# Attention phase: query blocks interleaved in pairs, with table-driven steps for query loads, output projection, accumulation and gating

A Trainium2 kernel in Tile, reviewed for correctness before it was run.

## The reference

~~~python
import numpy as np
import jax
import jax.numpy as jnp
def _softmax(x, axis=-1):
    return jax.nn.softmax(x, axis=axis)
def _gelu(x):
    return jax.nn.gelu(x, approximate=True)
def _silu(x):
    return jax.nn.silu(x)
def _sigmoid(x):
    return jax.nn.sigmoid(x)
def _layernorm(x, axis=-1, eps=1e-05):
    m = jnp.mean(x, axis=axis, keepdims=True)
    v = jnp.var(x, axis=axis, keepdims=True)
    return (x - m) / jnp.sqrt(v + eps)
def _scatter_add(tgt, idx, src, axis=0):
    return tgt.at[idx].add(src)
def _segment_sum(src, seg, n):
    return jax.ops.segment_sum(src, seg, n)
kernel_name = 'mk_recurrent_d1_jaxref_r8_622ddb'
def setup_inputs(seed: int=0):
    np.random.seed(seed)
    _w = jnp.asarray
    def _L0_attn_setup():
        import jax, jax.numpy as jnp
        import numpy as np
        import math
        B, S, DM = (1, 256, 512)
        H, HKV, HD = (32, 8, 128)
        EPS = 1e-06
        NEG_INF = -1e+30
        def _alibi_slopes(n_heads: int) -> np.ndarray:
            start = 2 ** (-2 ** (-(math.log2(n_heads) - 3)))
            return np.array([start * start ** i for i in range(n_heads)], dtype=np.float32)
        def _rmsnorm(t, w):
            tf = t.astype(jnp.float32)
            inv = jax.lax.rsqrt(jnp.mean(tf * tf, axis=-1, keepdims=True) + EPS)
            return (tf * inv * w).astype(t.dtype)
        key = jax.random.key(seed)
        ks = jax.random.split(key, 5)
        std = 0.02
        return {'x': jax.random.normal(ks[0], (B, S, DM), dtype=jnp.float32), 'Wq': jax.random.normal(ks[1], (H * HD, DM), dtype=jnp.float32) * std, 'Wk': jax.random.normal(ks[2], (HKV * HD, DM), dtype=jnp.float32) * std, 'Wv': jax.random.normal(ks[3], (HKV * HD, DM), dtype=jnp.float32) * std, 'Wo': jax.random.normal(ks[4], (H * HD, DM), dtype=jnp.float32).T * (std / math.sqrt(2 * 32)), 'q_norm_w': jnp.ones((HD,), dtype=jnp.float32), 'k_norm_w': jnp.ones((HD,), dtype=jnp.float32)}
    _L0_attn_in = _L0_attn_setup()
    def _L0_ffn_setup():
        import jax, jax.numpy as jnp
        import numpy as np
        GROUP_SIZE = 128
        def dequantize(imatrix, scales, zeros, group_size, out_dtype):
            rs = jnp.repeat(scales, group_size, axis=0)
            rz = jnp.repeat(zeros, group_size, axis=0)
            return ((imatrix.astype(rs.dtype) - rz.astype(rs.dtype)) * rs).astype(out_dtype)
        key = jax.random.key(seed)
        ks = jax.random.split(key, 10)
        H, I, G = (512, 1792, GROUP_SIZE)
        B, S = (4, 256)
        x = jax.random.normal(ks[0], (B, S, H), dtype=jnp.float32)
        gate_w = jax.random.randint(ks[1], (H, I), 0, 16, dtype=jnp.int32)
        gate_z = jax.random.randint(ks[2], (H // G, I), 0, 16, dtype=jnp.int32)
        gate_s = jax.random.uniform(ks[3], (H // G, I), dtype=jnp.float32) * 0.01
        up_w = jax.random.randint(ks[4], (H, I), 0, 16, dtype=jnp.int32)
        up_z = jax.random.randint(ks[5], (H // G, I), 0, 16, dtype=jnp.int32)
        up_s = jax.random.uniform(ks[6], (H // G, I), dtype=jnp.float32) * 0.01
        down_w = jax.random.randint(ks[7], (I, H), 0, 16, dtype=jnp.int32)
        down_z = jax.random.randint(ks[8], (I // G, H), 0, 16, dtype=jnp.int32)
        down_s = jax.random.uniform(ks[9], (I // G, H), dtype=jnp.float32) * 0.01
        return {'x': x, 'gate_w': gate_w, 'gate_z': gate_z, 'gate_s': gate_s, 'up_w': up_w, 'up_z': up_z, 'up_s': up_s, 'down_w': down_w, 'down_z': down_z, 'down_s': down_s}
    _L0_ffn_in = _L0_ffn_setup()
    _d = {'L0_attn_x': _L0_attn_in['x'], 'L0_attn_Wq': _L0_attn_in['Wq'], 'L0_attn_Wk': _L0_attn_in['Wk'], 'L0_attn_Wv': _L0_attn_in['Wv'], 'L0_attn_Wo': _L0_attn_in['Wo'], 'L0_attn_q_norm_w': _L0_attn_in['q_norm_w'], 'L0_attn_k_norm_w': _L0_attn_in['k_norm_w'], 'L0_ffn_gate_w': _L0_ffn_in['gate_w'], 'L0_ffn_gate_z': _L0_ffn_in['gate_z'], 'L0_ffn_gate_s': _L0_ffn_in['gate_s'], 'L0_ffn_up_w': _L0_ffn_in['up_w'], 'L0_ffn_up_z': _L0_ffn_in['up_z'], 'L0_ffn_up_s': _L0_ffn_in['up_s'], 'L0_ffn_down_w': _L0_ffn_in['down_w'], 'L0_ffn_down_z': _L0_ffn_in['down_z'], 'L0_ffn_down_s': _L0_ffn_in['down_s']}
    _x0 = _d['L0_attn_x']
    _d['L0_attn_x'] = jax.random.normal(jax.random.fold_in(jax.random.key(seed), 1), (1, 1024, 512), dtype=_x0.dtype)
    del _x0
    return _d
def reference(L0_attn_x, L0_attn_Wq, L0_attn_Wk, L0_attn_Wv, L0_attn_Wo, L0_attn_q_norm_w, L0_attn_k_norm_w, L0_ffn_gate_w, L0_ffn_gate_z, L0_ffn_gate_s, L0_ffn_up_w, L0_ffn_up_z, L0_ffn_up_s, L0_ffn_down_w, L0_ffn_down_z, L0_ffn_down_s):
    def _L0_attn_ref(x, Wq, Wk, Wv, Wo, q_norm_w, k_norm_w):
        import jax, jax.numpy as jnp
        import numpy as np
        import math
        B, S, DM = (1, 256, 512)
        H, HKV, HD = (32, 8, 128)
        EPS = 1e-06
        NEG_INF = -1e+30
        def _alibi_slopes(n_heads: int) -> np.ndarray:
            start = 2 ** (-2 ** (-(math.log2(n_heads) - 3)))
            return np.array([start * start ** i for i in range(n_heads)], dtype=np.float32)
        def _rmsnorm(t, w):
            tf = t.astype(jnp.float32)
            inv = jax.lax.rsqrt(jnp.mean(tf * tf, axis=-1, keepdims=True) + EPS)
            return (tf * inv * w).astype(t.dtype)
        b, s, _ = x.shape
        G = H // HKV
        q = (x @ Wq.T).reshape(b, s, H, HD).transpose(0, 2, 1, 3)
        k = (x @ Wk.T).reshape(b, s, HKV, HD).transpose(0, 2, 1, 3)
        v = (x @ Wv.T).reshape(b, s, HKV, HD).transpose(0, 2, 1, 3)
        q = _rmsnorm(q, q_norm_w)
        k = _rmsnorm(k, k_norm_w)
        qg = q.reshape(b, HKV, G, s, HD)
        scores = jnp.einsum('bkgqd,bksd->bkgqs', qg, k) / math.sqrt(HD)
        slopes = jnp.asarray(_alibi_slopes(H)).reshape(HKV, G)
        pos = jnp.arange(s, dtype=jnp.float32)
        rel = pos[None, :] - pos[:, None]
        bias = jnp.where(rel > 0, NEG_INF, slopes[:, :, None, None] * rel)
        attn = jax.nn.softmax(scores + bias[None], axis=-1)
        out = jnp.einsum('bkgqs,bksd->bkgqd', attn, v)
        out = out.reshape(b, H, s, HD).transpose(0, 2, 1, 3).reshape(b, s, H * HD)
        return out @ Wo.T
    def _L0_ffn_ref(x, gate_w, gate_z, gate_s, up_w, up_z, up_s, down_w, down_z, down_s):
        import jax, jax.numpy as jnp
        import numpy as np
        GROUP_SIZE = 128
        def dequantize(imatrix, scales, zeros, group_size, out_dtype):
            rs = jnp.repeat(scales, group_size, axis=0)
            rz = jnp.repeat(zeros, group_size, axis=0)
            return ((imatrix.astype(rs.dtype) - rz.astype(rs.dtype)) * rs).astype(out_dtype)
        dt = x.dtype
        gate_proj = dequantize(gate_w, gate_s, gate_z, GROUP_SIZE, dt)
        up_proj = dequantize(up_w, up_s, up_z, GROUP_SIZE, dt)
        down_proj = dequantize(down_w, down_s, down_z, GROUP_SIZE, dt)
        gate = jax.nn.silu(jnp.dot(x, gate_proj))
        up = jnp.dot(x, up_proj)
        return jnp.dot(gate * up, down_proj)
    x = L0_attn_x
    xn = _layernorm(x, axis=-1)
    s = _L0_attn_ref(xn, L0_attn_Wq, L0_attn_Wk, L0_attn_Wv, L0_attn_Wo, L0_attn_q_norm_w, L0_attn_k_norm_w)
    g = _silu(_L0_ffn_ref(xn, L0_ffn_gate_w, L0_ffn_gate_z, L0_ffn_gate_s, L0_ffn_up_w, L0_ffn_up_z, L0_ffn_up_s, L0_ffn_down_w, L0_ffn_down_z, L0_ffn_down_s))
    x = x + s * g
    return x
_drawn_inputs = setup_inputs
def setup_inputs(seed=0):
    import zlib
    import numpy as np
    out = dict(_drawn_inputs(seed))
    spreads = {'L0_attn_q_norm_w': (1.0, 0.6), 'L0_attn_k_norm_w': (1.0, 0.6)}
    factors = {'L0_attn_Wq': 8.0,
     'L0_attn_Wk': 8.0,
     'L0_attn_Wv': 5.924,
     'L0_attn_Wo': 5.873,
     'L0_ffn_gate_s': 8.0,
     'L0_ffn_up_s': 8.0,
     'L0_ffn_down_s': 8.0}
    for name, (base, spread) in spreads.items():
        noise = np.random.default_rng([zlib.crc32(name.encode()), seed]).standard_normal(out[name].shape)
        drawn = base * np.exp(spread * noise) if base else spread * noise
        out[name] = jnp.asarray(drawn.astype(out[name].dtype))
    for name, factor in factors.items():
        out[name] = (out[name] * factor).astype(out[name].dtype)
    return out
~~~

## The kernel before

This version passed the check below.

Parts that the change does not touch are left out, as marked.

~~~python
import math
from contextlib import ExitStack
import numpy as np
import concourse.bass as bass
import concourse.tile as tile
from concourse import mybir
from concourse.masks import make_identity
from concourse._compat import with_exitstack
F32 = mybir.dt.float32
F32R = mybir.dt.float32r
F16 = mybir.dt.float16
BF16 = mybir.dt.bfloat16
I32 = mybir.dt.int32
AF = mybir.ActivationFunctionType
ALU = mybir.AluOpType
AX = mybir.AxisListType
PSUM = bass.MemoryType.PSUM
DRAM = bass.MemoryType.DRAM
P = 128
S = 1024
DM = 512
H = 32
HKV = 8
NH = 4
HD = 128
FF = 1792
NI = FF // P
NT = S // P
HT = NT // 2
KT = DM // P
WARM = 40
QB = 256
NQT = QB // P
MAGIC = 0x5F3759DF
Q_SCALE = 2.0**11
P_SCALE = 2.0**14
V_SCALE = 2.0**14
X_SCALE = 2.0**4
W_SCALE = 2.0**14
FIRST_ORDER = (3, 2, 1, 0)
ORDER = (2, 3, 0, 1)
LAST_ORDER = (2, 3, 1, 0)
AV_LAG = 9
FINISH_BLOCK = 3
KEYS_BLOCK = 2
VALUES_BLOCK = 3
WO_SPLIT = 6
WO_SCALE = 8
WO_LOAD = 10
GATE_LOADS = [25, 26, 28, 30]
GATE_SUMS = [27, 28, 30, 31]
GATE_STEP = 2
PF_BUFS = 5
P16_BUFS = 5
_START = 2 ** (-(2 ** (-(math.log2(H) - 3))))
SLOPES = np.array([_START * _START**i for i in range(H)], dtype=np.float32)
STEEPER = [float(SLOPES[i]) / float(SLOPES[NH - 1]) for i in range(NH)]
@with_exitstack
def attention_gated_by_ffn_kernel(ctx, tc, x, gu_w, gu_z, gu_s, dn_w, dn_z, dn_s, wq, wkv, wo, qnw, knw, out):
    nc = tc.nc
    ve, se, ge, te, sp = nc.vector, nc.scalar, nc.gpsimd, nc.tensor, nc.sync
    const = ctx.enter_context(tc.tile_pool(name="const", bufs=1))
    dram = ctx.enter_context(tc.tile_pool(name="scratch", bufs=1, space=DRAM))
    psum = []
    def ps2(name):
        return psum[0].tile([P, 2, 512], F32, tag="s", name=name)
    def ps1(tag, name):
        return psum[0].tile([P, 512], F32, tag=tag, name=name)
    def rsqrt_seed(v, y):
        ve.tensor_scalar(y.bitcast(I32), v.bitcast(I32), 1, None, ALU.logical_shift_right)
        ve.tensor_scalar(y.bitcast(I32), y.bitcast(I32), -1, MAGIC, ALU.mult, ALU.add)
    def rsqrt(pool, v, y, name, meanwhile):
        t = pool.tile([P, v.shape[1]], F32, name=f"{name}_t")
# ... lines 74 to 77 left out
        ve.tensor_tensor(t, t, y, ALU.mult)
        ve.scalar_tensor_tensor(y, t, 1.5, y, ALU.add, ALU.mult)
    def split_r(src, hi, lo, meanwhile=lambda: None):
        se.copy(hi, src)
        meanwhile()
        ve.tensor_tensor(lo, src, hi.bitcast(F32) if hi.dtype == F32R else hi, ALU.subtract)
    def mm3(ps, lhs, rhs, first, last):
        (lh, ll), (rh, rl) = lhs, rhs
        te.matmul(ps, lhsT=lh, rhs=rh, start=first, stop=False)
        te.matmul(ps, lhsT=lh, rhs=rl, start=False, stop=False)
        te.matmul(ps, lhsT=ll, rhs=rh, start=False, stop=last)
    ident = const.tile([P, P], F32, name="ident")
    make_identity(nc, ident)
    ones_bf = const.tile([P, P], BF16, name="ones_bf")
    ve.memset(ones_bf, 1.0)
    rv = const.tile([P, HKV], F32, name="rv")
    swo = const.tile([P, HKV], F32, name="swo")
    swo16 = const.tile([P, HKV], BF16, name="swo16")
    sg = const.tile([P, HKV], F32, name="sg")
    isg = const.tile([P, HKV], F32, name="isg")
    rvs = const.tile([P, HKV], F32, name="rvs")
    wn = const.tile([P, HD], F32, name="wn")
    cs = const.tile([P, NH], F32, name="cs")
    rc = const.tile([P, 1], F32, name="rc")
    eps = const.tile([P, 3 * HKV // 2, NH], F32, name="eps")
    steep = const.tile([P, NH], F32, name="steep")
    for i in range(NH):
        ve.memset(steep[:, i : i + 1], (STEEPER[i] / Q_SCALE) ** 2)
    gsT = const.tile([P, NI, 2, KT], F32, name="gsT")
    kd = [dram.tile([P, 2, NT, 2 * HD], F16, name=f"kd{i}") for i in range(HKV // 2)]
    vd = [dram.tile([P, NT, 2 * HD], F16, name=f"vd{g}") for g in range(HKV)]
    qd = [dram.tile([NT, P, 2 * NH * HD], F16, name=f"qd{g}") for g in range(HKV)]
    ald = [dram.tile([1, 2 * HD], F32, name=f"ald{i}") for i in range(HKV // 2)]
    gd = dram.tile([NT, P, DM], F32, name="gd")
    left = ExitStack()
    xp = left.enter_context(tc.tile_pool(name="xnT", bufs=1))
    xth = xp.tile([P, KT, S], F16, name="xth")
    xtl = xp.tile([P, KT, S], F16, name="xtl")
    wp = left.enter_context(tc.tile_pool(name="w", bufs=1))
    wide = ctx.enter_context(tc.tile_pool(name="wide", bufs=2, side="right"))
    ffn = ExitStack()
    fp = ffn.enter_context(tc.tile_pool(name="ffn", bufs=1, side="right"))
    h = fp.tile([P, NI, S], F32, name="h")
    gp = ffn.enter_context(tc.tile_pool(name="gu", bufs=2, side="right"))
    fpsum = ffn.enter_context(tc.tile_pool(name="ffn_psum", bufs=4, space=PSUM))
    def pair(name):
        return fpsum.tile([P, 2, 512], F32, tag="pair", name=name)
    gu_raw, gu_int = {}, {}
    z16 = gp.tile([NI, KT * 256], F16, name="z16", bufs=1)
    pick = gp.tile([NI, NI, P], F16, name="pick", bufs=1)
    def gu_zeros():
        zt = gp.tile([NI, KT, 256], I32, tag="wi", name="zt", bufs=3)
# ... lines 130 to 132 left out
    def gu_load(it):
        wi = gp.tile([P, KT, 256], I32, tag="wi", name=f"gui{it}", bufs=3)
# ... lines 135 to 140 left out
    def gu_spread(it):
        ps = pair(f"z_ps{it}")
        for k in range(2):
            te.matmul(ps[:, k, :], lhsT=pick[:, it, :], rhs=z16[:, k * 512 : k * 512 + 512], start=True, stop=True)
        gu_raw[it, "z"] = ps.rearrange("p a c -> p (a c)").rearrange("p (k c) -> p k c", k=KT)
    def gu_subtract(it, m=None):
        if it not in gu_int:
            gu_int[it] = gp.tile([P, KT, 256], F16, tag="wq", name=f"guq{it}", bufs=3)
        c = slice(0, 256) if m is None else slice(m * P, m * P + P)
        ve.tensor_tensor(gu_int[it][:, :, c], gu_raw[it][:, :, c], gu_raw[it, "z"][:, :, c], ALU.subtract)
    gu_sums, behind = {}, ([], [])
    def gu_scaled(unit, m, j, ps):
        it, tb = unit
        w = ps.shape[1]
        if j == 0:
            if tb is None or m == 0:
                tag = m if tb is None else (it + tb + 1) % 2
                two = gu_sums[unit, "tile"] = gp.tile([P, 2, S], F32, tag=("gs", "us")[tag], name=f"g{m}_{it}_{tb}")
            else:
# ... lines 160 to 164 left out
        if j % 2 == 0:
            se.activation(a, ps, AF.Copy, scale=scale)
        else:
            ve.scalar_tensor_tensor(a, ps, scale, a, ALU.mult, ALU.add)
    def gu_first(m, banks):
        two = gp.tile([P, 2, S], F32, tag=("gs", "us")[m], name=f"g{m}_first")
        parts = [two[:, 0, :512], two[:, 1, :512], two[:, 0, 512:]]
        for j, a in enumerate(parts):
            se.activation(a, banks[j], AF.Copy, scale=gsT[:, 0, m, j : j + 1])
        gu_sums[(0, 0), m, 0] = parts[0]
        def rest():
            a, b, c = parts
            ve.scalar_tensor_tensor(c, banks[3], gsT[:, 0, m, 3:4], c, ALU.mult, ALU.add)
            ge.tensor_tensor(a, a, b, ALU.add)
            ge.tensor_tensor(a, a, c, ALU.add)
        return rest
    def gu_total(unit, m):
        a = gu_sums[unit, m, 0]
        ge.tensor_tensor(a, a, gu_sums.pop((unit, m, 2)), ALU.add)
    def gu_gate(unit):
        a = gu_sums[unit, 0, 0]
        se.activation(a, a, AF.Silu)
    def gu_h(unit):
        it, tb = unit
        cols = slice(0, S) if tb is None else slice(tb * 512, tb * 512 + 512)
        engine = ge if tb is None and it % 2 else ve
        engine.tensor_tensor(h[:, it, cols], gu_sums.pop((unit, 0, 0)), gu_sums.pop((unit, 1, 0)), ALU.mult)
    def gu_finish(k):
        if behind[k]:
            (gu_gate, gu_h)[k](behind[k].pop(0))
    def gu_unit(it, tb, subtract=None, first=False, halfway=lambda: None, finish=True, meanwhile=lambda: None, total=True):
        unit = (it, tb)
        w = gu_int[it]
        rest = []
        if subtract is not None and tb is not None:
            gu_spread(subtract)
        for m in range(2):
            ws = slice(m * P, m * P + P)
            banks = {}
            for j in range(KT):
                if tb is None:
                    banks[j] = pair(f"gu_ps{it}_{m}_{j}")
                    for x in (xth, xtl):
                        for k in range(2):
                            te.matmul(
                                banks[j][:, k, :], lhsT=w[:, j, ws], rhs=x[:, j, k * 512 : k * 512 + 512], start=x is xth, stop=x is xtl
                            )
                    banks[j] = banks[j].rearrange("p a c -> p (a c)")
                else:
                    if j % 2 == 0:
                        both = pair(f"gu_ps{it}_{tb}_{m}_{j}")
                    banks[j] = both[:, j % 2, :]
                    if not (first and m == 0):
                        for x in (xth, xtl):
                            te.matmul(
                                banks[j], lhsT=w[:, j, ws], rhs=x[:, j, tb * 512 : tb * 512 + 512], start=x is xth, stop=x is xtl
                            )
                    elif j == KT - 1:
                        for c in (0, 256):
                            for x in (xth, xtl):
                                for i in range(KT):
                                    te.matmul(
                                        banks[i][:, c : c + 256], lhsT=w[:, i, ws], rhs=x[:, i, c : c + 256], start=x is xth, stop=x is xtl
                                    )
                if tb is None:
                    gu_scaled(unit, m, j, banks[j])
                elif j % 2 and not first:
                    for i in (j - 1, j):
                        gu_scaled(unit, m, i, banks[i])
# ... lines 234 to 256 left out
    mv = [const.tile([P, HT, 2], F32, name=f"mv{i}") for i in range(2)]
    rstd, xs, xn, xt_ps, st = {}, {}, {}, {}, {}
    def ln_load(t):
        if t < HT:
            xs[t] = gp.tile([P, DM], F32, tag="dsi" if t % 2 else "dzi", name=f"xs{t}")
# ... lines 262 to 265 left out
    def ln_stats(t):
        st[t] = const.tile([P, 6], F32, tag="st", name=f"st{t}", bufs=3)
# ... lines 268 to 270 left out
    def ln_rstd(half, meanwhile=lambda: None):
        var = const.tile([P, HT], F32, name=f"var{half}")
        ve.tensor_scalar(var, mv[half][:, :, 1], 1e-5, 1.0 / X_SCALE**2, ALU.add, ALU.mult)
        rstd[half] = const.tile([P, HT], F32, name=f"rstd{half}")
        rsqrt(const, var, rstd[half], f"ln{half}", meanwhile)
    def ln_norm(t):
        half, r = divmod(t, HT)
        xn[t] = gp.tile([P, DM], F32, tag="hl" if t % 2 else "hh", name=f"xn{t}", bufs=3)
        if t in (HT, HT + 1):
            if t == HT:
                shift = const.tile([P, HT], F32, name="shift")
# ... lines 282 to 345 left out
    def dn_load(it):
        if it % 2 == 0:
            wi = gp.tile([P, 2, DM], I32, tag="wi", name=f"dni{it}", bufs=3)
            sp.dma_start(wi, dn_w[it * P : (it + 2) * P, :].rearrange("(t p) c -> p t c", p=P))
            dn_raw["pair"] = (wi, wi.bitcast(F32))
        zi = gp.tile([P, DM], I32, tag="dzi", name=f"dnz{it}")
        si = gp.tile([P, DM], F32, tag="dsi", name=f"dns{it}")
        sp.dma_start(zi, dn_z[it].partition_broadcast(P))
        sp.dma_start(si, dn_s[it].partition_broadcast(P))
        dn_raw[it] = tuple(w[:, it % 2, :] for w in dn_raw["pair"]) + (zi, si)
    def dn_dequant(it, engine=ge):
        wi, wf, zi, si = dn_raw[it]
        ve.tensor_tensor(wf, wi, zi, ALU.subtract)
        engine.tensor_tensor(wf, wf, si, ALU.mult)
    def dn_split_w(it):
        if it % 2 == 0:
            wh = gp.tile([P, 2, DM], F32R, tag="wq", name=f"dnh{it}", bufs=3)
            wl = gp.tile([P, 2, DM], F32R, tag="dwl", name=f"dnl{it}")
# ... lines 364 to 366 left out
    def dn_split_h(it, tb):
        hh = gp.tile([P, 512], F32R, tag="hh", name=f"hh{it}_{tb}", bufs=3)
        hl = gp.tile([P, 512], F32R, tag="hl", name=f"hl{it}_{tb}", bufs=3)
# ... lines 370 to 372 left out
    def wo_squares_load(g):
        wo_raw[g] = gp.tile([P, NH, DM], F32, tag=("gs", "us")[g % 2], name=f"wo_sq{g}")
# ... lines 375 to 378 left out
    qwb = wp.tile([P, HD], F32, name="qwb")
    kwb = wp.tile([P, HD], F32, name="kwb")
    wm = wp.tile([P, 1], F32, name="wm")
# ... lines 382 to 393 left out
    def finish_step():
        for f in finishing.pop(clock[0], ()):
            f()
        clock[0] += 1
    def defer(steps, f):
        finishing.setdefault(clock[0] + steps, []).append(f)
    def spare(k, name):
        return ps2(name)[:, 0, :] if k else pair(name)[:, 0, :]
    class Projection:
# ... lines 403 to 407 left out
        def load(self, j):
            if j == 0:
                self.raw = wide.tile([P, KT, 512], F32, tag="wide", name=f"w{self.name}")
            sp.dma_start(self.raw[:, j], (wq if self.kind == "q" else wkv)[self.i, :, j])
        def squares(self):
            self.sa = wp.tile([P, NH], F32, tag="sa", name=f"sa_{self.name}")
            self.sb = wp.tile([P, NH], BF16, tag="sb", name=f"sb_{self.name}")
            self.sq = wp.tile([P, KT, 256], BF16, tag="sq", name=f"sq_{self.name}")
# ... lines 416 to 422 left out
        def norms(self):
# ... lines 424 to 429 left out
            self.am = wp.tile([P, NH], F32, tag="am", name=f"am_{self.name}", bufs=2)[:, :n]
# ... lines 431 to 436 left out
            if self.kind == "kv":
                self.al = wp.tile([P, 256], F32, tag="al", name=f"al{self.i}")
# ... lines 439 to 445 left out
        def factors(self):
            if self.kind == "kv":
                self.ri = wp.tile([P, 2], F32, tag="ri", name=f"ri{self.i}")
# ... lines 449 to 453 left out
        def split_head(self, i):
            if i == 0:
                self.wh = wp.tile([P, KT, 512], F16, tag="wh", name=f"wh_{self.name}", bufs=2)
                self.wl = wp.tile([P, KT, 512], F16, tag="wl", name=f"wl_{self.name}", bufs=2)
# ... lines 458 to 465 left out
        def tile(self, t):
            n, half, r = self.n, t // HT, t % HT
            if r == 0:
                self.f[half] = fq.tile([P, HT, n, HD], F32, tag="f", name=f"f_{self.name}_{half}", bufs=3)
                self.ss[half] = fq.tile([P, HT, n], F32, tag="ss", name=f"ss_{self.name}_{half}", bufs=3)
                self.jk = wp.tile([P, NH, HD], BF16, tag="jk", name=f"jk_{self.name}_{half}")
# ... lines 472 to 476 left out
            for i in range(n):
                se.activation(
                    self.jk[:, i],
                    ps[:, i * HD : (i + 1) * HD],
                    AF.Square,
                    scale=STEEPER[i] / Q_SCALE if self.kind == "q" else 1.0,
                    accum_out=self.ss[half][:, r, i : i + 1],
                )
            if self.kind == "kv":
                if t == 0:
                    self.v16 = vp16.tile([P, 2, NT, 2, HD], F16, tag="v16", name=f"v16_{self.i}")
                v16 = self.v16[:, :, t]
                vp = ps[:, 256:512].rearrange("p (g d) -> p g d", g=2)
                se.copy(v16[:, :, 0, :], vp)
                ve.tensor_tensor(v16[:, :, 1, :], vp, v16[:, :, 0, :], ALU.subtract)
# ... lines 492 to 496 left out
        def inverse(self, half):
            m = HT * self.n
            a = fq.tile([P, m], F32, tag="ms", name=f"ms_{self.name}_{half}")
            y = fq.tile([P, m], F32, tag="inv", name=f"inv_{self.name}_{half}")
            w = fq.tile([P, m], F32, tag="nwt", name=f"nwt_{self.name}_{half}")
            ve.scalar_tensor_tensor(
# ... lines 503 to 506 left out
                ALU.mult,
                ALU.add,
            )
            self.inv[half] = (y, a, w)
            if self.by_root:
                se.activation(y, a, AF.Sqrt)
            else:
                rsqrt_seed(a, y)
        def newton(self, half, first):
            y, a, w = self.inv[half]
            if first and self.by_root:
                ve.reciprocal(y, y)
            ge.tensor_tensor(w, a, y, ALU.mult)
            ge.tensor_tensor(w, w, y, ALU.mult)
            ge.tensor_scalar(w, w, -0.5, 1.5, ALU.mult, ALU.add)
            ge.tensor_tensor(y, y, w, ALU.mult)
        def normalize(self, t):
            half, r, n = t // HT, t % HT, self.n
            f = self.f[half][:, r]
            ib = self.inv[half][0][:, n * r : n * r + n].unsqueeze(2).to_broadcast([P, n, HD])
            ge.tensor_tensor(f, f, ib, ALU.mult)
        def halves(self, t):
            f = self.f[t // HT][:, t % HT]
            n = self.n
            if self.kind == "q":
                a16 = fq.tile([P, 2, n, HD], F16, tag="a16", name=f"q16_{self.i}_{t}", bufs=5)
                hi, lo = a16[:, 0], a16[:, 1]
            else:
                a16 = fq.tile([P, 2, 2, HD], F16, tag="a16", name=f"k16_{self.i}_{t}", bufs=5)
# ... lines 536 to 538 left out
            ve.tensor_tensor(lo, f, hi, ALU.subtract)
            defer(2 if self.k == len(projections) - 1 else 1, lambda: self.transposed(t, a16))
        def transposed(self, t, a16):
            tr = fq.tile([P, 2 * self.n, P], F16, tag="tr", name=f"tr_{self.name}_{t}", bufs=5)
            sp.dma_start_transpose(tr, a16.rearrange("p a g d -> p (a g d)"))
            defer(4 if self.k == len(projections) - 1 else 2, lambda: self.store(t, tr))
        def store(self, t, tr):
            if self.kind == "q":
# ... lines 547 to 549 left out
    projections = []
    for pr in range(HKV // 2):
        for kind, i in (("kv", pr), ("q", 2 * pr), ("q", 2 * pr + 1)):
            projections.append(Projection(len(projections), kind, i))
    def prepare(k, t):
        if k < len(projections):
            p = projections[k]
            if t == -1:
                p.squares()
            elif t == 1:
                p.norms()
            elif t == 2:
                p.scale()
            elif t == 6:
                p.factors()
            if 2 <= t < 2 + p.n:
                p.split_head(t - 2)
            elif p.kind == "kv" and 4 <= t < 6:
                p.split_values(t - 4)
    def down_begin():
# ... lines 570 to 572 left out
    for it in range(3, NI):
# ... lines 574 to 576 left out
        gu_unit(
            it,
            None,
            it + 1 if not last else None,
            meanwhile={NI - 2: lambda: dn_dequant(0, ve), NI - 1: down_begin}.get(it, lambda: None),
            total=not last,
        )
        if it == NI - 5:
# ... lines 585 to 594 left out
    for it in range(NI):
        for tb in range(2):
# ... lines 597 to 608 left out
            wh, wl = dn_w_hl[it]
            hh, hl = dn_h_hl.pop((it, tb))
            for i in range(4):
                c = slice(i * P, i * P + P)
                mm3(acc[tb][i], (hh[:, c], hl[:, c]), (wh, wl), it == 0, it == NI - 1)
            if tb:
                if 0 <= it - 3 < HKV:
                    wo_squares_load(it - 3)
                if 0 <= it - 5 < HKV:
                    wo_squares(it - 5)
                if it in (1, 2):
                    gu_total((NI - 1, None), it - 1)
                elif it == 3:
                    gu_finish(0)
                elif it == 4:
                    gu_finish(1)
                elif it == 5:
                    norm_weights()
                elif NI - 6 <= it < NI - 1:
                    prepare(0, 8 - NI + it)
                if it == NI - 2:
# ... lines 630 to 636 left out
    psum.append(ctx.enter_context(tc.tile_pool(name="psum", bufs=2, space=PSUM)))
    vp16 = left.enter_context(tc.tile_pool(name="values", bufs=1))
    fq = ctx.enter_context(tc.tile_pool(name="finish", bufs=2, side="right"))
    ap1 = ctx.enter_context(tc.tile_pool(name="attn1", bufs=2, side="right"))
    def queue_half(p, half):
        last = p is projections[-1]
        def due(steps, i, f):
            t = half * HT + i
            c = TILES - early + BS * (NB * (1 + t // 2) + FINISH_BLOCK) + 4 * (t % 2) if last else clock[0] + i
            finishing.setdefault(c + steps, []).append(f)
        due(0, 0, lambda: p.inverse(half))
        if p.by_root:
            due(1, 0, lambda: p.newton(half, True))
        else:
            for i in range(3):
                due((i + 1) // 2, 0, lambda i=i: p.newton(half, i == 0))
        for i in range(HT):
            t = half * HT + i
            due(4, i, lambda t=t: p.halves(t))
            due(2, i, lambda t=t: p.normalize(t))
    NB = S // QB
    blocks = [(g, qb) for g in range(HKV) for qb in (FIRST_ORDER if g == 0 else ORDER if g < HKV - 1 else LAST_ORDER)]
    units = [(g, qb, hh) for g, qb in blocks for hh in range(NH)]
    kT, vT, qT, woh, wol = {}, {}, {}, {}, {}
    trel, pT, oT, wor = {}, {}, {}, {}
    def load_keys(g):
        kT[g] = ap1.tile([P, NT, 2, P], F16, tag="kT", name=f"kT{g}")
        sp.dma_start(kT[g].rearrange("p t a k -> p t (a k)"), kd[g // 2][:, g % 2])
    def load_values(g):
        vT[g] = ap1.tile([P, NT, 2, HD], F16, tag="vT", name=f"vT{g}")
        sp.dma_start(vT[g].rearrange("p t a d -> p t (a d)"), vd[g])
    def load_queries(g, qb):
        qT[g, qb] = ap1.tile([P, NQT, 2, NH, P], F16, tag="qT", name=f"qT{g}_{qb}")
        sp.dma_start(
            qT[g, qb].rearrange("p t a g q -> p t (a g q)"), qd[g][qb * NQT : (qb + 1) * NQT].rearrange("t p c -> p t c")
        )
    def wo_factors(k):
        if k == 0:
            ve.tensor_tensor(rvs, rv, rv, ALU.mult)
            ve.tensor_tensor(swo16, rvs, swo, ALU.mult)
        elif k == 1:
            wo_ps.append(ps2("wo_ps")[:, 0, :HKV])
            te.matmul(wo_ps[0], lhsT=ones_bf, rhs=swo16, start=True, stop=True)
        else:
            ve.tensor_scalar(sg, wo_ps.pop(), 1.0 / W_SCALE**2, 1e-30, ALU.mult, ALU.max)
            rsqrt_seed(sg, sg)
            ve.reciprocal(isg, sg)
            ve.tensor_tensor(rvs, rv, sg, ALU.mult)
    def load_wo(g, i):
        wor[g, i] = late[0].tile([P, DM], F32, tag="wor", name=f"wor{g}_{i}", bufs=4)
        sp.dma_start(wor[g, i], wo[(g * NH + i) * HD : (g * NH + i + 1) * HD, :])
    def scale_wo(g, i):
        ge.tensor_scalar(wor[g, i], wor[g, i], rvs[:, g : g + 1], None, ALU.mult)
    def split_wo(g, i):
        woh[g, i] = late[0].tile([P, DM], F16, tag="woh", name=f"woh{g}_{i}", bufs=5)
        wol[g, i] = late[0].tile([P, DM], F16, tag="wol", name=f"wol{g}_{i}", bufs=5)
        raw = wor.pop((g, i))
        se.copy(woh[g, i], raw)
        ge.tensor_tensor(wol[g, i], raw, woh[g, i], ALU.subtract)
    def relative(g):
        rel = trel[g] = ap1.tile([P, S], F32, tag="trel", name=f"trel{g}")
        if g == 0:
            ge.iota(rel, pattern=[[-1, S]], base=S - P, channel_multiplier=1, allow_small_or_imprecise_dtypes=True)
            ge.affine_select(rel, rel, pattern=[[-1, S]], compare_op=ALU.is_ge, fill=1e20, base=S - P, channel_multiplier=1)
            ge.tensor_scalar(rel, rel, rc, float(SLOPES[NH - 1]), ALU.mult, ALU.mult)
        else:
            ge.tensor_scalar(rel, trel[g - 1], float(SLOPES[g * NH + NH - 1] / SLOPES[g * NH - 1]), None, ALU.mult)
    s_ps, pf, rows16, p16, av_ps, op_ps = {}, {}, {}, {}, {}, {}
    def scores(u, qt):
        g, qb, hh = units[u]
        w = (NQT * qb + qt + 1) * P
        ps = ps2(f"s{u}_{qt}").rearrange("p a c -> p (a c)")
        q = qT[g, qb][:, qt]
        for c0 in range(0, w, 512):
            c1 = min(w, c0 + 512)
            kt = kT[g][:, c0 // P : c1 // P]
            mm3(ps[:, c0:c1], (q[:, 0, hh, :], q[:, 1, hh, :]), (kt[:, :, 0, :], kt[:, :, 1, :]), True, True)
        s_ps[u, qt] = ps[:, :w]
    def exponentials(u, qt):
        ps = s_ps.pop((u, qt))
        w = ps.shape[1]
        if qt == 0:
            rows16[u] = [ap1.tile([P, NQT], F32, tag=f"row{k}", name=f"row{k}_{u}", bufs=4) for k in range(4)]
        least, total, inverse, scale = rows16[u]
        p = ap1.tile([P, S], F32, tag="pf", name=f"pf{u}_{qt}", bufs=PF_BUFS)[:, :w]
        c = slice(qt, qt + 1)
        g, qb, hh = units[u]
        ve.tensor_tensor_reduce(p, ps, trel[g][:, S - w :], cs[:, hh : hh + 1], 3e38, ALU.add, ALU.min, least[:, c])
        se.activation(p, p, AF.Exp, bias=least[:, c], scale=-1.0, accum_out=total[:, c])
        pf[u, qt] = p.rearrange("p (t k) -> p t k", k=P)
    def split_hi(u, qt):
        least, total, inverse, scale = rows16[u]
        if qt == 0:
            ve.reciprocal(inverse, total)
            se.activation(scale, inverse, AF.Copy, scale=P_SCALE)
        nk = pf[u, qt].shape[1]
        p16[u, qt] = ap1.tile([P, NT, 2, P], F16, tag="p16", name=f"p16_{u}_{qt}", bufs=P16_BUFS)[:, :nk]
        se.activation(p16[u, qt][:, :, 0, :], pf[u, qt], AF.Copy, scale=scale[:, qt : qt + 1])
    def split_lo(u, qt):
        p, h16 = pf.pop((u, qt)), p16.pop((u, qt))
        nk = p.shape[1]
        if qt == 0:
            pool, tag = (wide, "wide") if u % 4 < 2 else (late[0], "pT")
            pT[u] = pool.tile([P, NT, 2, QB], F16, tag=tag, name=f"pT{u}", bufs=2)
        hi, lo, scale = h16[:, :, 0, :], h16[:, :, 1, :], rows16[u][3][:, qt : qt + 1]
        ve.scalar_tensor_tensor(lo, p, scale, hi, ALU.mult, ALU.subtract)
        sp.dma_start_transpose(
            pT[u][:, :nk, :, qt * P : qt * P + P].rearrange("p t a q -> p (t a) q"), h16.rearrange("p t a k -> p (t a k)")
        )
    def values(u, part, between):
        g, qb, hh = units[u]
        nk = NQT * (qb + 1)
        if part == 0:
            av_ps[u] = ps1("o", f"av{u}")[:, :QB]
        ps = av_ps[u]
        per = nk // NQT
        for kt in range(part * per, part * per + per):
            if kt % per == per - 1:
                between()
            c0 = max(0, kt - NQT * qb) * P
            mm3(
                ps[:, c0:],
                (vT[g][:, kt, 0, :], vT[g][:, kt, 1, :]),
                (pT[u][:, kt, 0, c0:], pT[u][:, kt, 1, c0:]),
                kt == 0,
                kt == nk - 1,
            )
    def heads_hi(u):
        oh = late[0].tile([P, QB], F16, tag="oh", name=f"oh{u}", bufs=8)
        ol = late[0].tile([P, QB], F16, tag="ol", name=f"ol{u}", bufs=8)
        se.activation(oh, av_ps[u], AF.Copy, scale=1.0 / P_SCALE)
        oT[u] = (oh, ol)
    def heads_lo(u):
        oh, ol = oT[u]
        ve.scalar_tensor_tensor(ol, av_ps.pop(u), 1.0 / P_SCALE, oh, ALU.mult, ALU.subtract)
    nb = len(units) // NH
    def out_proj(b, i, part):
        if part == 0:
            op_ps[b, i] = last_ps[i] if b == nb - 1 else ps1("m", f"op{b}_{i}")
        oh, ol = oT[b * NH + part]
        g = blocks[b][0]
        cols = slice(i * P, i * P + P)
        mm3(op_ps[b, i], (oh[:, cols], ol[:, cols]), (woh[g, part], wol[g, part]), part == 0, part == NH - 1)
    gates = {}
    def gate_load(b):
        g, qb = blocks[b]
        gx = fq.tile([P, 2, NQT, DM], F32, tag="f", name=f"gx{qb}", bufs=3)
        t0 = qb * NQT
        sp.dma_start(gx[:, 0], gd[t0 : t0 + NQT].rearrange("t p c -> p t c"))
        sp.dma_start(gx[:, 1], x[t0 * P : (t0 + NQT) * P, :].rearrange("(t p) c -> p t c", p=P))
        gates[b] = gx
    def gate_partial(b, i):
        g, qb = blocks[b]
        gx, yt = gates[b], y_[0][:, qb * NQT + i, :]
        ge.tensor_tensor(yt, yt, gx[:, 0, i], ALU.mult)
        ge.tensor_tensor(yt, yt, gx[:, 1, i], ALU.add)
    def accumulate(b, i):
        g, qb = blocks[b]
        ps = op_ps.pop((b, i))
        t = qb * NQT + i
        yt = y_[0][:, t, :]
        undo = isg[:, g : g + 1]
        if g == 0:
            ve.tensor_scalar(yt, ps, undo, None, ALU.mult)
        elif g < HKV - 1:
            ve.scalar_tensor_tensor(yt, ps, undo, yt, ALU.mult, ALU.add)
        else:
            gt = gates[b][:, 0, i]
            ve.scalar_tensor_tensor(gt, ps, undo, gt, ALU.mult, ALU.mult)
            (ge if (b, i) == (nb - 2, NQT - 1) else ve).tensor_tensor(gt, gt, yt, ALU.add)
            sp.dma_start(out[t * P : (t + 1) * P, :], gt)
    order = [(u, qt) for u in range(len(units)) for qt in range(NQT)]
    nn, BS = len(order), NH * NQT
    late, y_ = [], []
    TILES = NT * len(projections)
    def at(n):
        return order[n] if 0 <= n < nn else None
    def step(n):
        nonlocal last_ps
        if n < nn:
            u, qt = order[n]
            g, qb, hh = units[u]
            b = u // NH
            if qt == 0 and hh == 1 and b + 1 < nb:
                load_queries(*blocks[b + 1])
            if qt == 0 and hh == 3 and g + 1 < HKV:
                if b % NB == KEYS_BLOCK:
                    relative(g + 1)
                    load_keys(g + 1)
                elif b % NB == VALUES_BLOCK:
                    load_values(g + 1)
            scores(u, qt)
        done = at(n - AV_LAG - 1)
        done = done[0] if done and done[1] == NQT - 1 else None
        if done is not None:
            heads_hi(done)
        for stage, lag in ((exponentials, 1), (split_hi, NQT + 1), (split_lo, NQT + 2)):
            if at(n - lag):
                stage(*at(n - lag))
        if done is not None:
            heads_lo(done)
        b, r = divmod(n - AV_LAG - BS - 2, BS)
        if 0 <= b < nb - 1 and r % NH == NH - 1 and n < nn + AV_LAG + 1:
            accumulate(b, r // NH)
        finish_step()
        m = n - AV_LAG - BS - 1
        def project():
            b, r = divmod(m, BS)
            if 0 <= b < nb - 1:
                out_proj(b, *divmod(r, NH))
        if at(n - AV_LAG):
            values(*at(n - AV_LAG), project)
        else:
            project()
        if done is not None and done // NH == nb - 1:
            if done % NH == 0:
                last_ps = [ps2(f"op_last{i}")[:, 0, :] for i in range(NQT)]
            for i in range(NQT):
                out_proj(nb - 1, i, done % NH)
            if done % NH == NH - 1:
                accumulate(nb - 2, NQT - 1)
                for i in range(NQT):
                    accumulate(nb - 1, i)
        b, r = divmod(n - AV_LAG, BS)
        if r == 2 and b in GATE_LOADS:
            gate_load(nb - NB + GATE_LOADS.index(b))
        if b in GATE_SUMS and 0 <= r - GATE_STEP < NQT:
            gate_partial(nb - NB + GATE_SUMS.index(b), r - GATE_STEP)
        for lead, act in ((WO_SPLIT, split_wo), (WO_SCALE, scale_wo), (WO_LOAD, load_wo)):
            w, r = divmod(m + lead, NB * BS)
            if 0 <= w < HKV and r in range(0, 2 * NH, 2):
                act(w, r // 2)
    last_ps, wo_ps = None, []
    relative(0)
    last_kv = len(projections) - 3
    WO_FACTORS = [(last_kv, 5), (last_kv, 7), (last_kv + 1, 0)]
    early = 0
    for k, p in enumerate(projections):
        if k == len(projections) - 3:
            load_keys(0)
            load_values(0)
            load_queries(*blocks[0])
        for t in range(NT):
            prepare(k + 1, t)
            if t == NT - 2:
                prepare(k + 2, -1)
            if k + 2 < len(projections) and t < KT:
                projections[k + 2].load(t)
            if t == HT:
                p.undo()
            if (k, t) in WO_FACTORS:
                wo_factors(WO_FACTORS.index((k, t)))
            p.tile(t)
            finish_step()
            if t % HT == HT - 1:
                queue_half(p, t // HT)
            if k >= len(projections) - 2 and t % 2 == 0:
                step(early)
                early += 1
    left.close()
    late.append(ctx.enter_context(tc.tile_pool(name="attn2", bufs=2)))
    y_.append(late[0].tile([P, NT, DM], F32, name="y", bufs=1))
    for n in range(early, nn + AV_LAG + 1):
        step(n)
def kernel(**inputs):
    import concourse.bacc as bacc
    from concourse.bass_utils import run_bass_kernel_spmd
    a = {n: np.asarray(v) for n, v in inputs.items()}
    gu = np.stack([a["L0_ffn_gate_w"].reshape(KT, P, NI, P), a["L0_ffn_up_w"].reshape(KT, P, NI, P)], axis=3)
    gs = np.stack([a["L0_ffn_gate_s"].reshape(KT, NI, P), a["L0_ffn_up_s"].reshape(KT, NI, P)], axis=2)
    wq = a["L0_attn_Wq"].T.reshape(KT, P, HKV, NH * HD)
    wk = a["L0_attn_Wk"].T.reshape(KT, P, HKV // 2, 2 * HD)
    wv = a["L0_attn_Wv"].T.reshape(KT, P, HKV // 2, 2 * HD)
    laid = {
        "x": a["L0_attn_x"].reshape(S, DM),
# ... lines 912 to 922 left out
    }
    nc = bacc.Bacc("TRN2", target_bir_lowering=False, num_devices=1)
    arrays, args = {}, []
    for name, v in laid.items():
        v = np.ascontiguousarray(v)
        arrays[f"in_{name}"] = v
        args.append(nc.dram_tensor(f"in_{name}", v.shape, mybir.dt.from_np(v.dtype), kind="ExternalInput").ap())
    args.append(nc.dram_tensor("out_y", (S, DM), F32, kind="ExternalOutput").ap())
    ET = mybir.EngineType
# ... lines 932 to 936 left out
~~~

## The change

The change interleaves a long and a short query block of one key/value group head by head, so that the work per step is more even; the last group keeps single blocks. Output projections, accumulations and query loads move from arithmetic on the step number or the unit number to tables (`op_at`, `acc_at`, `q_at`, `op_first`) built ahead of the loop. Towards the end, two projection parts may share a step so that the backlog drains by the last step. The pools grow to hold the extra live tiles: four `qT` slots, and twelve slots each for `oh` and `ol`.

~~~diff
--- before.py
+++ after.py
@@ -36,23 +36,23 @@
 P_SCALE = 2.0**14
 V_SCALE = 2.0**14
 X_SCALE = 2.0**4
 W_SCALE = 2.0**14
-FIRST_ORDER = (3, 2, 1, 0)
-ORDER = (2, 3, 0, 1)
-LAST_ORDER = (2, 3, 1, 0)
+FIRST_ORDER = ((3, 0), (2, 1))
+ORDER = ((2, 1), (3, 0))
+LAST_ORDER = ((2,), (3,), (1,), (0,))
 AV_LAG = 9
+KEYS_STEP = 22
+VALUES_STEP = 30
 FINISH_BLOCK = 3
-KEYS_BLOCK = 2
-VALUES_BLOCK = 3
 WO_SPLIT = 6
 WO_SCALE = 8
 WO_LOAD = 10
-GATE_LOADS = [25, 26, 28, 30]
-GATE_SUMS = [27, 28, 30, 31]
-GATE_STEP = 2
+GATE_LOADS = [211, 219, 235, 259]
+GATE_SUMS = [227, 243, 251, 263]
 PF_BUFS = 5
 P16_BUFS = 5
+OH_BUFS = 12
 _START = 2 ** (-(2 ** (-(math.log2(H) - 3))))
 SLOPES = np.array([_START * _START**i for i in range(H)], dtype=np.float32)
 STEEPER = [float(SLOPES[i]) / float(SLOPES[NH - 1]) for i in range(NH)]
 @with_exitstack
@@ -654,10 +654,10 @@
             t = half * HT + i
             due(4, i, lambda t=t: p.halves(t))
             due(2, i, lambda t=t: p.normalize(t))
     NB = S // QB
-    blocks = [(g, qb) for g in range(HKV) for qb in (FIRST_ORDER if g == 0 else ORDER if g < HKV - 1 else LAST_ORDER)]
-    units = [(g, qb, hh) for g, qb in blocks for hh in range(NH)]
+    blocks = [(g, qbs) for g in range(HKV) for qbs in (FIRST_ORDER if g == 0 else ORDER if g < HKV - 1 else LAST_ORDER)]
+    units = [(g, qb, hh) for g, qbs in blocks for hh in range(NH) for qb in qbs]
     kT, vT, qT, woh, wol = {}, {}, {}, {}, {}
     trel, pT, oT, wor = {}, {}, {}, {}
     def load_keys(g):
         kT[g] = ap1.tile([P, NT, 2, P], F16, tag="kT", name=f"kT{g}")
@@ -665,9 +665,9 @@
     def load_values(g):
         vT[g] = ap1.tile([P, NT, 2, HD], F16, tag="vT", name=f"vT{g}")
         sp.dma_start(vT[g].rearrange("p t a d -> p t (a d)"), vd[g])
     def load_queries(g, qb):
-        qT[g, qb] = ap1.tile([P, NQT, 2, NH, P], F16, tag="qT", name=f"qT{g}_{qb}")
+        qT[g, qb] = ap1.tile([P, NQT, 2, NH, P], F16, tag="qT", name=f"qT{g}_{qb}", bufs=4)
         sp.dma_start(
             qT[g, qb].rearrange("p t a g q -> p t (a g q)"), qd[g][qb * NQT : (qb + 1) * NQT].rearrange("t p c -> p t c")
         )
     def wo_factors(k):
@@ -761,53 +761,69 @@
                 kt == 0,
                 kt == nk - 1,
             )
     def heads_hi(u):
-        oh = late[0].tile([P, QB], F16, tag="oh", name=f"oh{u}", bufs=8)
-        ol = late[0].tile([P, QB], F16, tag="ol", name=f"ol{u}", bufs=8)
+        oh = late[0].tile([P, QB], F16, tag="oh", name=f"oh{u}", bufs=OH_BUFS)
+        ol = late[0].tile([P, QB], F16, tag="ol", name=f"ol{u}", bufs=OH_BUFS)
         se.activation(oh, av_ps[u], AF.Copy, scale=1.0 / P_SCALE)
-        oT[u] = (oh, ol)
+        oT[units[u]] = (oh, ol)
     def heads_lo(u):
-        oh, ol = oT[u]
+        oh, ol = oT[units[u]]
         ve.scalar_tensor_tensor(ol, av_ps.pop(u), 1.0 / P_SCALE, oh, ALU.mult, ALU.subtract)
-    nb = len(units) // NH
-    def out_proj(b, i, part):
+    final = blocks[-1][0], blocks[-1][1][0]
+    def out_proj(g, qb, i, part):
         if part == 0:
-            op_ps[b, i] = last_ps[i] if b == nb - 1 else ps1("m", f"op{b}_{i}")
-        oh, ol = oT[b * NH + part]
-        g = blocks[b][0]
+            op_ps[g, qb, i] = last_ps[i] if (g, qb) == final else ps1("m", f"op{g}_{qb}_{i}")
+        oh, ol = oT[g, qb, part]
         cols = slice(i * P, i * P + P)
-        mm3(op_ps[b, i], (oh[:, cols], ol[:, cols]), (woh[g, part], wol[g, part]), part == 0, part == NH - 1)
+        mm3(op_ps[g, qb, i], (oh[:, cols], ol[:, cols]), (woh[g, part], wol[g, part]), part == 0, part == NH - 1)
     gates = {}
-    def gate_load(b):
-        g, qb = blocks[b]
+    def gate_load(qb):
         gx = fq.tile([P, 2, NQT, DM], F32, tag="f", name=f"gx{qb}", bufs=3)
         t0 = qb * NQT
         sp.dma_start(gx[:, 0], gd[t0 : t0 + NQT].rearrange("t p c -> p t c"))
         sp.dma_start(gx[:, 1], x[t0 * P : (t0 + NQT) * P, :].rearrange("(t p) c -> p t c", p=P))
-        gates[b] = gx
-    def gate_partial(b, i):
-        g, qb = blocks[b]
-        gx, yt = gates[b], y_[0][:, qb * NQT + i, :]
+        gates[qb] = gx
+    def gate_partial(qb, i):
+        gx, yt = gates[qb], y_[0][:, qb * NQT + i, :]
         ge.tensor_tensor(yt, yt, gx[:, 0, i], ALU.mult)
         ge.tensor_tensor(yt, yt, gx[:, 1, i], ALU.add)
-    def accumulate(b, i):
-        g, qb = blocks[b]
-        ps = op_ps.pop((b, i))
+    def accumulate(g, qb, i, other=False):
+        ps = op_ps.pop((g, qb, i))
         t = qb * NQT + i
         yt = y_[0][:, t, :]
         undo = isg[:, g : g + 1]
         if g == 0:
             ve.tensor_scalar(yt, ps, undo, None, ALU.mult)
         elif g < HKV - 1:
             ve.scalar_tensor_tensor(yt, ps, undo, yt, ALU.mult, ALU.add)
         else:
-            gt = gates[b][:, 0, i]
+            gt = gates[qb][:, 0, i]
             ve.scalar_tensor_tensor(gt, ps, undo, gt, ALU.mult, ALU.mult)
-            (ge if (b, i) == (nb - 2, NQT - 1) else ve).tensor_tensor(gt, gt, yt, ALU.add)
+            (ge if other else ve).tensor_tensor(gt, gt, yt, ALU.add)
             sp.dma_start(out[t * P : (t + 1) * P, :], gt)
     order = [(u, qt) for u in range(len(units)) for qt in range(NQT)]
     nn, BS = len(order), NH * NQT
+    op_at, acc_at, q_at, op_first = {}, {}, {}, {}
+    begin, free = 0, 0
+    for k, (g, qbs) in enumerate(blocks[:-1]):
+        steps = BS * len(qbs)
+        for qb, lead in zip(blocks[k + 1][1], (6, 10) if steps > BS else (2,)):
+            q_at.setdefault(begin + lead, []).append((blocks[k + 1][0], qb))
+        begin += steps
+        due = begin + AV_LAG + 1
+        n, taken = max(free, due), 0
+        op_first.setdefault(g, n)
+        for qb in qbs:
+            for i in range(NQT):
+                for part in range(NH):
+                    op_at.setdefault(n, []).append((g, qb, i, part))
+                    if part == NH - 1:
+                        acc_at.setdefault(n + 1, []).append((g, qb, i))
+                    taken += 1
+                    if taken == 2 or n < due + NH or k < len(blocks) - 3:
+                        n, taken = n + 1, 0
+        free = n + (taken > 0)
     late, y_ = [], []
     TILES = NT * len(projections)
     def at(n):
         return order[n] if 0 <= n < nn else None
@@ -815,16 +831,15 @@
         nonlocal last_ps
         if n < nn:
             u, qt = order[n]
             g, qb, hh = units[u]
-            b = u // NH
-            if qt == 0 and hh == 1 and b + 1 < nb:
-                load_queries(*blocks[b + 1])
-            if qt == 0 and hh == 3 and g + 1 < HKV:
-                if b % NB == KEYS_BLOCK:
+            for due in q_at.get(n, ()):
+                load_queries(*due)
+            if g + 1 < HKV:
+                if n % (NB * BS) == KEYS_STEP:
                     relative(g + 1)
                     load_keys(g + 1)
-                elif b % NB == VALUES_BLOCK:
+                elif n % (NB * BS) == VALUES_STEP:
                     load_values(g + 1)
             scores(u, qt)
         done = at(n - AV_LAG - 1)
         done = done[0] if done and done[1] == NQT - 1 else None
@@ -834,39 +849,39 @@
             if at(n - lag):
                 stage(*at(n - lag))
         if done is not None:
             heads_lo(done)
-        b, r = divmod(n - AV_LAG - BS - 2, BS)
-        if 0 <= b < nb - 1 and r % NH == NH - 1 and n < nn + AV_LAG + 1:
-            accumulate(b, r // NH)
+        if n < nn + AV_LAG + 1:
+            for due in acc_at.get(n, ()):
+                accumulate(*due)
         finish_step()
-        m = n - AV_LAG - BS - 1
         def project():
-            b, r = divmod(m, BS)
-            if 0 <= b < nb - 1:
-                out_proj(b, *divmod(r, NH))
+            for due in op_at.get(n, ()):
+                out_proj(*due)
         if at(n - AV_LAG):
             values(*at(n - AV_LAG), project)
         else:
             project()
-        if done is not None and done // NH == nb - 1:
-            if done % NH == 0:
+        if done is not None and units[done][:2] == final:
+            g, qb, hh = units[done]
+            if hh == 0:
                 last_ps = [ps2(f"op_last{i}")[:, 0, :] for i in range(NQT)]
             for i in range(NQT):
-                out_proj(nb - 1, i, done % NH)
-            if done % NH == NH - 1:
-                accumulate(nb - 2, NQT - 1)
+                out_proj(g, qb, i, hh)
+            if hh == NH - 1:
+                for due in acc_at.get(nn + AV_LAG + 1, ()):
+                    accumulate(*due, other=True)
                 for i in range(NQT):
-                    accumulate(nb - 1, i)
-        b, r = divmod(n - AV_LAG, BS)
-        if r == 2 and b in GATE_LOADS:
-            gate_load(nb - NB + GATE_LOADS.index(b))
-        if b in GATE_SUMS and 0 <= r - GATE_STEP < NQT:
-            gate_partial(nb - NB + GATE_SUMS.index(b), r - GATE_STEP)
+                    accumulate(g, qb, i)
+        if n in GATE_LOADS:
+            gate_load(LAST_ORDER[GATE_LOADS.index(n)][0])
+        for i in range(NQT):
+            if n - i in GATE_SUMS:
+                gate_partial(LAST_ORDER[GATE_SUMS.index(n - i)][0], i)
         for lead, act in ((WO_SPLIT, split_wo), (WO_SCALE, scale_wo), (WO_LOAD, load_wo)):
-            w, r = divmod(m + lead, NB * BS)
-            if 0 <= w < HKV and r in range(0, 2 * NH, 2):
-                act(w, r // 2)
+            for g, first in op_first.items():
+                if n + lead - first in range(0, 2 * NH, 2):
+                    act(g, (n + lead - first) // 2)
     last_ps, wo_ps = None, []
     relative(0)
     last_kv = len(projections) - 3
     WO_FACTORS = [(last_kv, 5), (last_kv, 7), (last_kv + 1, 0)]
@@ -874,9 +889,10 @@
     for k, p in enumerate(projections):
         if k == len(projections) - 3:
             load_keys(0)
             load_values(0)
-            load_queries(*blocks[0])
+            for qb in blocks[0][1]:
+                load_queries(0, qb)
         for t in range(NT):
             prepare(k + 1, t)
             if t == NT - 2:
                 prepare(k + 2, -1)
~~~

## The check

The check is the build for the chip, then a run in the instruction-level simulator with its race detector on. The run must end, and the outputs must be finite and agree with the reference within bounds. The ways it can end:

A. it passes
B. a data race: two accesses to the same memory (SBUF, PSUM or DRAM) that nothing orders, a PSUM bank conflict among them
C. a semaphore race: a wait that different increments can meet, or an increment or clear that is not ordered with a wait and can change what the wait sees
D. deadlock or hang: instructions wait on each other for ever, whether the build finds the cycle, the simulator stops, or the run times out
E. NaN or inf turns up in an output or on the way
F. wrong values: finite, but they differ from the reference by more than the check allows
G. a read of memory that was never written or still holds another tile's data, or an access out of bounds
H. the build refuses the kernel: no space, an operand or instruction that the hardware rules do not allow, or a check of the builder such as low-precision accumulation
I. the chip stops the program with an error

## The review, before the run

**Schedule tables.** There are 18 blocks and 256 tile steps. For paired blocks k = 0..13, `due = begin + AV_LAG + 1` gives 16k+26, and the 16 parts occupy 16k+26..16k+41, so `free` equals the `due` of the next paired block. The last group runs at 250..257, then two parts per step at 258..261 and 262..265. The only entry past the loop is `acc_at[266]` = (7,1,1), which the final step, n = 265, handles with `other=True`. No projection or accumulation is lost or repeated.

**`oT` before use.** The last unit of a block reaches `heads_hi` at begin+9, and its first `out_proj` comes no earlier than begin+10. The key is now `units[u]`, matching `oT[g, qb, part]`. The final block uses its heads in the same step, after `heads_lo`.

**`oh`/`ol` slots.** A paired block produces heads at 16k+11+2j. Its first query block's heads are last read at 16k+30+hh, the second's at 16k+38+hh. Counting live tiles at each new head gives 9, 10, 10, 9, 9, 10, 10, 9. Across the switch to single blocks the peak is also 10. Twelve slots suffice, so program order is feasible without a slot cycle. Even oldest-first reuse would only make a head wait one step for a matmul that does not depend on it.

**`woh`/`wol`, five slots.** A group's part p is last read at 32g+54+p. `split_wo` for the next group runs at 32g+52+2i, at the end of the step after `project`. Live count stays at 5. `op_first[7]` = 250 keeps the same spacing.

**`qT`, four slots.** Block k+1 loads at 16k+6 and 16k+10, while block k holds two slots. Block k-1 was last read at 16k-1. Both tiles of block 0 load before step 0. The last projection's queries are stored by about step 158, while (7,2) is loaded at 214.

**Keys, values, `trel`.** Steps 22 and 30 modulo 32 equal the old positions. `kT`, `vT` and `trel` of g-1 are dead by 32g+8 at the latest.

**`pT`.** It still rotates by `u % 4`. `split_lo` for u+4 starts at 2u+12, and `values` ends at 2u+10. Early steps reach only u = 0 and 1, which use `wide`, so `late[0]` is not touched before it exists. The columns read by `values` are exactly those the two `split_lo` transposes write.

**PSUM.** `s`, `o` and `m` use 4+2+2 = 8 banks. `m` groups run one after another, and each accumulate is emitted before the next group starts. `op_last` takes both `s` slots at 259; the last scores are consumed at 256. In the attention steps each accumulation group has its own bank, so no start flag there clears another group's bits; the Trainium skill's PSUM page says such a clear covers the whole bank.

**Gating.** `gate_partial` needs all of groups 0..6 in `y`. Group 6 accumulates qb 2 at 222/226, qb 1 at 230/234, qb 3 at 238/242 and qb 0 at 246/250. The sums start at 227 (qb 2), 243 (qb 3), 251 (qb 1) and 263 (qb 0), all later. Group 7 accumulates at 254/258, 260/262, 264/266 and 265, after the matching sums. The fourth `gx`, at 259, reuses the slot of qb 2, whose last accumulate and store are emitted at 258.

**Names.** No visible code uses the removed constants or `nb`. The `due` inside `queue_half` is a local function, so the new outer `due` does not shadow it.

**SBUF space, the least trusted place.** Per partition: `late` 63,488 bytes, `wide` 16,384, `finish` about 45,632, `attn1` 82,432, visible constants about 2,600. That totals about 210,500. The Trainium skill's SBUF page leaves about 208 KiB, or 212,992 bytes. The change adds 12,288 bytes and leaves roughly 2.4 KB. Only a few KB of omitted `const`, `wide` or `finish` tiles would break the build. The FFN phase was already near 206,000 bytes and fitted, which bounds the hidden constants, and those visible are tiny.

**Numerics.** Scales and split arithmetic are unchanged. Accumulation order over groups is kept for each output tile.

Chances: A 0.83, B 0.01, C 0.01, D 0.03, E 0.01, F 0.03, G 0.01, H 0.06, I 0.01.

Forecast: A

## The result

The version passed the check.

## An earlier try

An earlier version of this change deadlocked:

~~~text
DeadlockException: Deadlock detected!
Tile gx0_12736 (needed by I-12737, InstDMACopy from kernel.py::783) is waiting for a slot of tag 'f' of pool 'finish' (bufs=3); all of that tag's slots are held by gx1_12200, gx2_11426, gx3_11697.
Tile p16_126_1_12854 (needed by I-12855, InstActivation from kernel.py::734) is waiting for a slot of tag 'p16' of pool 'attn1' (bufs=5); all of that tag's slots are held by p16_124_0_12721, p16_124_1_12748, p16_125_0_12780, p16_125_1_12802, p16_126_0_12836.
If the tiles on a line above must be live at the same time, raise bufs= for their tag or give some of them another tag.
  line 948, in kernel: with tile.TileContext(nc) as tc, tc.manual_schedule(engines={ET.PE, ET.DVE, ET.Activation, ET.Pool, ET.SP}):
~~~

From that version to this one:

~~~diff
--- before.py
+++ after.py
@@ -41,20 +41,20 @@
 ORDER = ((2, 1), (3, 0))
 LAST_ORDER = ((2,), (3,), (1,), (0,))
 AV_LAG = 9
 KEYS_STEP = 22
 VALUES_STEP = 30
 FINISH_BLOCK = 3
 WO_SPLIT = 6
 WO_SCALE = 8
 WO_LOAD = 10
-GATE_LOADS = [211, 219, 235, 251]
-GATE_SUMS = [227, 243, 251, 259]
+GATE_LOADS = [211, 219, 235, 259]
+GATE_SUMS = [227, 243, 251, 263]
 PF_BUFS = 5
 P16_BUFS = 5
 OH_BUFS = 12
 _START = 2 ** (-(2 ** (-(math.log2(H) - 3))))
 SLOPES = np.array([_START * _START**i for i in range(H)], dtype=np.float32)
 STEEPER = [float(SLOPES[i]) / float(SLOPES[NH - 1]) for i in range(NH)]
 @with_exitstack
 def attention_gated_by_ffn_kernel(ctx, tc, x, gu_w, gu_z, gu_s, dn_w, dn_z, dn_s, wq, wkv, wo, qnw, knw, out):
     nc = tc.nc
~~~

## Why

It holds because every slot that the new tables hand out again has had its last user emitted earlier in the code. The earlier try shows what happens when one does not.

**The fourth `gx`.** Tag `f` has `bufs=3`, and `gate_load` makes four tiles, in the order qb 2, 3, 1, 0. In the passing version they load at 211, 219, 235 and 259.

- The tables place the projection of (7,2) at steps 250..257. Its accumulates, and their `sp.dma_start(out[t * P : (t + 1) * P, :], gt)`, come at 254 and 258.
- The load at the end of step 259 therefore follows the last user of `gx2`. Step 258 would be the earliest that does, because `accumulate` precedes `gate_load` within a step.
- In the earlier try the fourth load stood at the end of step 251. At that point `gx2`, `gx3` and `gx1` were held, and the earliest to finish, `gx2`, had its last use at 258.

In code order the waiter, the `gx0` load, comes first, and the store that lets `gx2` go comes later. Both are issued by SP. The printed line lists `ET.SP` in `manual_schedule`, which fits SP keeping its order. On that reading the load waits for `gx2`, and `gx2` waits for a store behind that load.

The second line of the message follows from the first:

- `p16_124_0` is order index 248. Its `split_lo`, with the `sp.dma_start_transpose`, comes in step 252, behind the blocked load.
- `p16_126_1` is index 253, so its `split_hi` comes in step 256. It waits for one of five slots whose transposes are all queued behind the same load.

The only difference shown between the two versions is two list entries, so the runs decide this point. Whether the move of the last `GATE_SUMS` entry from 259 to 263 was needed is not run. In code order 259 would still follow the load.

**`oh` and `ol`.** Paired blocks keep heads longer. At step 16k+27 the eight heads of block k are all unread to the end, and a ninth is made. The count peaks at 10, against `OH_BUFS = 12`.

With the old 8 slots, the `heads_hi` of step 16k+27 would need a tile last read by `out_proj` at 16k+30. `heads_lo` would stop the Vector engine in step 27, `scores` would run out of `s` slots in step 29, and the Tensor engine would never reach step 30. That is a count (not run).

**`qT`.** Block k+1 loads at 16k+6 and 16k+10 while block k reads its two tiles until 16k+15. With `bufs=4` all four fit. With two, a load would sit on SP in front of transposes that later steps need (not run).

**Gating order.** `accumulate` for the last group writes in place over `gates[qb][:, 0, i]`, which `gate_partial` reads. Every partial comes first: 227/228 against 254/258, 243/244 against 260/262, 251/252 against 264/265 (the second is table entry 266, run in step 265), and 263/264 against 265. Group 6 finishes adding to each `y` tile before its partial, the last at 250 for qb 0. A partial placed too early or too late could give wrong values without any slot error (not run).

**Table end.** `acc_at[266]` lies past the loop, whose last step is 265. The `other=True` branch in the final step picks it up. Without that branch one output tile would never be stored (not run).

**`woh` and `wol`.** Live tiles peak at 5 of 5 slots. `op_first` is set from `n`, not `due`, so `split_wo` for the last group keeps its distance at 244..250.

**What stays open.** The evidence does not give the remaining SBUF margin, the size of the numerical error, or whether fewer `oh` or `qT` slots would build.

## On a chip

The pass covers slot order, races and values as the simulator models them. The Trainium skill's page on ScalarE activation LUTs measures `exp` on trn2 as off by up to 165 ULP over inputs in [1, 2), and nothing shown says whether the simulator reproduces that or how wide the check's bounds are. Speed on the chip is not shown either.

## The review in hindsight

The forecast was right. The step that decided it was: "The fourth `gx`, at 259, reuses the slot of qb 2, whose last accumulate and store are emitted at 258." That is the ordering the earlier try broke by loading at 251, and the review reached it by expanding the tables into step numbers. The counts for `oh`, `woh`, `qT` and the gating steps were made the same way and hold when recounted, except that the `woh` count peaks at 5 and does not stay there.

The ranking is open to question. The review called SBUF space "the least trusted place" and gave a refused build twice the chance of a deadlock. Yet its own numbers showed the `gx` reuse clearing its last holder by a single step, with the waiting load and the releasing store both on SP. That margin was thin, though not the thinnest: at step 32g+54 `split_wo` reuses a `woh` slot in the same step as its last read, behind it in code order.

The space argument also leaned on "The FFN phase was already near 206,000 bytes and fitted" without showing the sum. The build did accept the allocation, but how much room is left is not shown.

## What to carry to other kernels

When a schedule moves from arithmetic to tables, expand the tables into step numbers. For each tile that reuses a slot, check that the holder's last user is emitted before the new tile's first write. A load placed too early on a queue that also carries the store releasing its slot can deadlock the build, as the load at step 251 did. The tile named second in such a message may only be stuck behind the first, so start from the wait whose holder is released by later code on the same queue.
